# A change to a kernel

A Trainium2 kernel in raw Bass. Each change is traced through the code before it is run; then its result is given, and at the end why.

## The inputs

The reference program's inputs, by name, type and shape:

~~~text
x: float32 [32, 32, 256]
itok_B_1_198: int32 [32]
itok_B_0_7: int32 [32]
L0_cond_weights: float32 [200, 32, 32]
L0_ffn_ln1_w: float32 [256]
L0_ffn_ln2_w: float32 [256]
L0_ffn_wq: float32 [256, 2048]
L0_ffn_wk: float32 [256, 512]
L0_ffn_wv: float32 [256, 512]
L0_ffn_wo: float32 [2048, 256]
L0_ffn_gate_w: float32 [32, 256]
L0_ffn_bias_e: float32 [32]
L0_ffn_weg: float32 [32, 256, 128]
L0_ffn_weu: float32 [32, 256, 128]
L0_ffn_wed: float32 [32, 128, 256]
L0_ffn_wsg: float32 [256, 128]
L0_ffn_wsu: float32 [256, 128]
L0_ffn_wsd: float32 [128, 256]
L1_cond_weights: float32 [8, 32, 32]
L1_ffn_U: float32 [8, 256, 64]
L1_ffn_V: float32 [8, 64, 256]
L1_ffn_W1: float32 [256, 256]
L1_ffn_b1: float32 [256]
L1_ffn_W2: float32 [256, 8]
L1_ffn_b2: float32 [8]
~~~

## The kernel

This version passes the check below. Parts that the changes do not touch are left out, as marked.

~~~python
import numpy as np
import concourse.bass as bass
from concourse import mybir
from contextlib import ExitStack
B, S, H = 32, 32, 256
TOK = B * S
P = 128
NT = TOK // P
BT = P // S
HC = H // P
HQ, HKV, D = 16, 4, 128
GQ = HQ // HKV
NPAIR = HKV // 2
FR = D // 2
NC = 2
CT = NT // NC
CW = TOK // NC
E, K, I = 32, 4, 128
# ... lines 19 to 21 left out
MOE_TILES = TOK * K // P + E
# ... lines 23 to 35 left out
C_PART = C_ROW0 + E
C_PMOD = C_PART + 1
C_TOK = C_PMOD + 1
C_END = C_TOK + NT
# ... lines 40 to 56 left out
def build(nc, x, cond0, cond1, w_cond0, w_cond1, consts, ln1, ln2, wq, wk, wv, wo, gate, bias_e,
          weg, weu, wed, wsg, wsu, wsd, u_t, v_t, w1, b1, w2, b2, out):
    F32, BF16, I32, U32 = mybir.dt.float32, mybir.dt.bfloat16, mybir.dt.int32, mybir.dt.uint32
    ALU, ACT, AX = mybir.AluOpType, mybir.ActivationFunctionType, mybir.AxisListType.X
    ctx = ExitStack()
    with ctx:
        def sb(name, shape, dt=F32):
            return ctx.enter_context(nc.sbuf_tensor(name, shape, dt))
        def sem(name):
            return ctx.enter_context(nc.semaphore(name))
        cst = sb("cst", [P, C_END])
# ... lines 68 to 75 stand in the diff
        ss = sb("ss", [P, NT])
        rs = sb("rs", [P, 3, CT])
        gate_sb = sb("gate_sb", [P, HC, E])
        bias_sb = sb("bias_sb", [P, E])
# ... lines 80 to 92 left out
        rank = sb("rank", [P, NT, E])
# ... lines 94 to 112 left out
        arena = sb("arena", [P, sum(sizes.values())])
# ... lines 114 to 125 left out
        q_sb = part("q").rearrange("p (u e b j s) -> p u e b j s", u=2, e=2, b=CT * BT, j=GQ)
        k_sb = part("k").rearrange("p (u e b g s) -> p u e b g s", u=2, e=2, b=CT * BT, g=2)
        v_sb = part("v").rearrange("p (i n) -> p i n", i=CT)
        pr = part("pr").rearrange("p (n i s b k) -> p n i s b k", n=2, i=2, s=2, b=BT)
        prT = part("prT").rearrange("p (n i s q) -> p n i s q", n=2, i=2, s=2)
        oT = part("oT").rearrange("p (h t) -> p h t", h=HQ)
        GU = E * HC * 2 * I
        wgu_sb = arena[:, 0:GU].rearrange("p (e c m n) -> p e c m n", e=E, c=HC, m=2)
        wed_sb = arena[:, GU:GU + E * H].rearrange("p (e n) -> p e n", e=E)
        GU_EARLY = starts["q"] // (HC * 2 * I)
        assert GU + E * H <= starts["pr"]
# ... lines 137 to 143 stand in the diff
            assert free[0] <= at
            return arena[:, free[0] - n:free[0]]
        xg = late(XB * H).rearrange("p (n t) -> p n t", n=XB)
        xgT = late(2 * H).rearrange("p (n c t) -> p n c t", n=2, c=HC)
# ... lines 148 to 160 left out
        x_again = late(NT * H).rearrange("p (i t) -> p i t", i=NT)
        ut_sb = late(KR // P * H).rearrange("p (m n) -> p m n", n=H)
        vt_sb = late(HC * KR).rearrange("p (c n) -> p c n", c=HC)
        w1_sb = late(HC * H).rearrange("p (c n) -> p c n", c=HC)
# ... lines 165 to 170 stand in the diff
        ps = ctx.enter_context(nc.psum_tensor("ps", [P, 8, 512], F32))
        ident = cst[:, C_IDENT:C_COS]
# ... lines 173 to 189 stand in the diff
        scores_filled = sem("scores_filled")
        scores_read = sem("scores_read")
        shifted = sem("shifted")
        exp_done = sem("exp_done")
        probs_ready = sem("probs_ready")
        probsT_filled = sem("probsT_filled")
        probsT_ready = sem("probsT_ready")
        pv_filled = sem("pv_filled")
        o_copied_act = sem("o_copied_act")
        o_copied_dve = sem("o_copied_dve")
        ld_router = sem("ld_router")
        ld_moe = sem("ld_moe")
        ld_again = sem("ld_again")
        ld_l1 = sem("ld_l1")
        x2s_ready = sem("x2s_ready")
        squares_done = sem("squares_done")
        logits_shifted = sem("logits_shifted")
        logits_exp = sem("logits_exp")
        chosen_ready = sem("chosen_ready")
        tri_ready = sem("tri_ready")
        shared_tanh = sem("shared_tanh")
# ... lines 211 to 243 left out
        vx_ready = sem("vx_ready")
        vxT_filled = sem("vxT_filled")
        vxT_ready = sem("vxT_ready")
        o_filled = sem("o_filled")
# ... lines 248 to 263 stand in the diff
        for job in jobs:
            who = "dve" if job[0] in DVE_JOBS else "act"
            count[who] += 1
            freed_by[job] = (dve_freed if who == "dve" else act_freed, count[who])
        def slot(job):
            n = place[job] % 2
            return ps[:, 2 * n:2 * n + 2, :]
        def wait_filled(eng, job):
# ... lines 272 to 278 stand in the diff
        def o_src(b):
            return ps[:, 4 + b, :].rearrange("p (i j q) -> p i j q", i=2, q=S)
# ... lines 281 to 292 stand in the diff
            sp.dma_start(wv_sb[:], wv).then_inc(ld_qkv, 16)
            sp.dma_start(wo_sb[:], wo).then_inc(ld_wo, 16)
            for dst, src in ((gate_sb[:], gate), (bias_sb[:], bias_e.broadcast_to([P, E])),
                             (ln2_sb[:], ln2.broadcast_to([P, H])), (wsg_sb[:], wsg), (wsu_sb[:], wsu), (wsd_sb[:], wsd)):
                sp.dma_start(dst, src).then_inc(ld_router, 16)
            sp.wait_ge(zeros_ready, 1)
            sp.dma_start(token_map.rearrange("(p a n) o -> p a (n o)", p=P, n=P),
                         zeros_i[:, None, :].broadcast_to([P, E * TOK // P // P, P])).then_inc(map_cleared, 16)
            x_rows = xd.rearrange("(i p) t -> p i t", p=P)
            sp.wait_ge(x2s_ready, 1)
            sp.dma_start(x_rows[:, 0:CT, :], xs[:, 0:CT, :]).then_inc(xn_stored, 16)
            sp.wait_ge(rope_done, len(ropes))
            for e0, e1 in ((0, GU_EARLY), (GU_EARLY, E)):
                if e0:
                    sp.wait_ge(scores_filled, 2 * len(units))
                for m, w in enumerate((weg, weu)):
                    sp.dma_start(wgu_sb[:, e0:e1, :, m, :], w[:, e0:e1]).then_inc(ld_moe, 16)
            sp.wait_ge(pv_filled, 2 * len(units))
            sp.dma_start(wed_sb, wed).then_inc(ld_moe, 16)
            sp.wait_ge(x2s_ready, 2)
            sp.dma_start(x_rows[:, CT:NT, :], xs[:, CT:NT, :]).then_inc(xn_stored, 16)
            sp.wait_ge(*freed_by["wo", 1])
            sp.dma_start(x_again, x.rearrange("(i b) c t -> (b c) i t", b=BT)).then_inc(ld_again, 16)
            for dst, src in ((ut_sb, u_t), (vt_sb, v_t), (w1_sb, w1), (b1_sb, b1), (w2_sb, w2),
                             (b2_sb, b2.broadcast_to([P, NSUB]))):
                sp.dma_start(dst, src).then_inc(ld_l1, 16)
            def store_y(n, k):
                sp.wait_ge(y_copied, n + 1)
                sp.dma_start(yd[bass.ds(n * P, P), :], ye[:, k, :]).then_inc(y_stored[k], 16)
            with sp.Fori(0, MOE_TILES // XB) as g:
                for k in range(XB):
                    store_y(g * XB + k, k)
            o_t = out.rearrange("(i b) c t -> i (b c) t", b=BT)
            for i in range(NT):
                sp.wait_ge(final_ready, i + 1)
                sp.dma_start(o_t[i], h_sb[:, i, :]).then_inc(stored, 16)
# ... lines 329 to 340 stand in the diff
                u = units.index((c, g))
                pool.wait_ge(rope_prod, n + 1)
                if u >= 2:
                    pool.wait_ge(scores_filled, 2 * (u - 1))
                a = rope_c[:, n % 2].rearrange("p e (b s) -> p e b s", s=S)
                b = rope_s[:, n % 2].rearrange("p e (b s) -> p e b s", s=S)
                if kind == "k":
                    for s in range(2):
                        lanes = slice(FR * s, FR * s + FR)
                        last = nc.gpsimd.tensor_tensor(k_sb[lanes, u % 2, :, :, s, :], a[lanes], b[lanes], ALU.add)
# ... lines 351 to 357 left out
            for c in range(NC):
                pool.wait_ge(rows_ready, c + 1)
                for i in range(c * CT, (c + 1) * CT):
                    for k in range(K):
                        pool.indirect_dma_start(out=token_map, out_offset=bass.IndirectOffsetOnAxis(ap=row_i[:, i, k:k + 1], axis=0),
                                                in_=tok_i[:, i:i + 1], in_offset=None).then_inc(scattered, 16)
            pool.wait_ge(blocks_ready, 1)
            pool.wait_ge(scattered, 16 * NT * K)
            pool.indirect_dma_start(out=tile_tok_i[0:MOE_TILES, :], out_offset=None,
                                    in_=token_map.rearrange("(a n) o -> a (n o)", n=P),
                                    in_offset=bass.IndirectOffsetOnAxis(ap=block_i[0:MOE_TILES, :], axis=0)).then_inc(map_gathered, 16)
            pool.wait_ge(tables_ready, 1)
            pool.wait_ge(xn_stored, 32)
            for n in range(MOE_TILES):
                if n >= XB:
                    pool.wait_ge(x_filled, n - XB + 1)
                pool.indirect_dma_start(out=xg[:, n % XB, :], out_offset=None, in_=xd,
                                        in_offset=bass.IndirectOffsetOnAxis(ap=src_i[:, n:n + 1], axis=0)
# ... lines 376 to 378 left out
            for i in range(NT):
                if i >= 2:
                    pool.wait_ge(combined, i - 1)
                for k in range(K):
                    pool.indirect_dma_start(out=yg[:, i % 2, k, :], out_offset=None, in_=yd,
                                            in_offset=bass.IndirectOffsetOnAxis(ap=slot_i[:, i, k:k + 1], axis=0)
# ... lines 385 to 401 stand in the diff
                last.then_inc(act_freed, 1)
            def copy_v(c):
                for n in range(CT // 2):
                    wait_filled(act, ("v", c, n))
                    nc.scalar.activation(v_sb[:, 2 * n:2 * n + 2, :], slot(("v", c, n)), ACT.Copy).then_inc(act_freed, 1)
# ... lines 407 to 410 left out
            def copy_probsT(u):
                for s in range(2):
                    act.wait_ge(probsT_filled, 2 * u + s + 1)
                    nc.scalar.activation(prT[:, s], ps[:, 6 + s, :].rearrange("p (i k t) -> p i k t", i=2, k=2),
                                         ACT.Copy).then_inc(probsT_ready, 1)
            def copy_o(u):
                c, g = units[u]
                for n in range(2):
                    act.wait_ge(pv_filled, 2 * u + n + 1)
# ... lines 420 to 425 stand in the diff
            copy_o(0)
            exps(1)
            copy_probsT(1)
            copy_o(1)
            copy_v(1)
            exps(2)
            def squares(c):
                act.wait_ge(dve_freed, freed_by["wo", c][1])
                for i in range(c * CT, (c + 1) * CT):
                    last = nc.scalar.activation(xs[:, i, :], h_sb[:, i, :], ACT.Square, accum_out=ss[:, i:i + 1])
                last.then_inc(squares_done, 1)
            def router(c):
                wait_filled(act, ("x2T", c))
                nc.scalar.activation(xT[:, :, c * CW:(c + 1) * CW], slot(("x2T", c)), ACT.Copy).then_inc(act_freed, 1)
# ... lines 440 to 442 left out
                wait_filled(act, ("shared_gu", c))
                if c:
                    act.wait_ge(ring_filled, place["shared_y", c - 1] + 1)
                nc.scalar.activation(sh[:], slot(("shared_gu", c))[:, 0, :], ACT.Tanh, scale=0.5).then_inc(shared_tanh, 1)
# ... lines 447 to 455 left out
            def copy_x(n, k, first):
# ... lines 457 to 459 left out
                nc.scalar.activation(xgT[:, k % 2], ps[:, k % 2, 0:H].rearrange("p (c t) -> p c t", c=HC),
                                     ACT.Copy).then_inc(x_copied, 1)
            def tanh(n, k, first):
# ... lines 463 to 465 left out
                nc.scalar.activation(th[:, k % 2], ps[:, 2 + k % 2, 0:I], ACT.Tanh, scale=0.5).then_inc(tanh_done, 1)
            def copy_y(n, k, first):
# ... lines 468 to 470 left out
                nc.scalar.activation(ye[:, k, :], ps[:, 6 + k % 2, 0:H], ACT.Copy).then_inc(y_copied, 1)
# ... lines 472 to 498 left out
            for i in range(NT):
                act.wait_ge(z_filled, i + 1)
                nc.scalar.activation(zT[:, i % 2], ps[:, 0, 0:H].rearrange("p (c t) -> p c t", c=HC), ACT.Copy).then_inc(z_copied, 1)
                if i:
                    act.wait_ge(vxT_filled, i)
                    nc.scalar.activation(vxT[:, (i - 1) % 2], ps[:, 5, :].rearrange("p (m t) -> p m t", t=P),
                                         ACT.Copy).then_inc(vxT_ready, 1)
# ... lines 506 to 510 left out
                nc.scalar.activation(al[:, i % 2, 1], al[:, i % 2, 0], ACT.Exp, accum_out=al[:, i % 2, 3, 1:2]).then_inc(alpha_exp, 1)
            act.wait_ge(vxT_filled, NT)
            nc.scalar.activation(vxT[:, (NT - 1) % 2], ps[:, 5, :].rearrange("p (m t) -> p m t", t=P), ACT.Copy).then_inc(vxT_ready, 1)
        @block.vector
        def _(dve):
            step = [0]
            def link(ins):
                step[0] += 1
                ins.then_inc(dve_step, 1)
                dve.wait_ge(dve_step, step[0])
            def rsqrt_mean(c, v, y, t):
                link(nc.vector.tensor_scalar(v, ss[:, c * CT:(c + 1) * CT], 1.0 / H, EPS, ALU.mult, ALU.add))
                link(nc.vector.tensor_scalar(y.bitcast(I32), v.bitcast(I32), -0.5, RSQRT_SEED, ALU.mult, ALU.add))
                for _ in range(3):
# ... lines 525 to 549 stand in the diff
                if n >= 2:
                    dve.wait_ge(rope_done, n - 1)
                y = slot(job).rearrange("p e (b s) -> p e b s", s=S)
                shape = [P, 2, CW // S, S]
                nc.vector.tensor_tensor(rope_c[:, n % 2].rearrange("p e (b s) -> p e b s", s=S), y,
                                        cosT[:, None, None, :].broadcast_to(shape), ALU.mult)
                ins = nc.vector.tensor_tensor(rope_s[:, n % 2].rearrange("p e (b s) -> p e b s", s=S), y[:, ::-1],
                                              sinT[:, :, None, :].broadcast_to(shape), ALU.mult)
                ins.then_inc(dve_freed, 1)
                dve.wait_ge(dve_freed, freed_by[job][1])
# ... lines 560 to 570 left out
            def softmax_norm(u):
                for n in range(2):
# ... lines 573 to 575 left out
                    nc.vector.tensor_tensor(rows_of(n), rows_of(n), st[:, n, 2, :, None].broadcast_to([P, CT * BT, S]),
                                            ALU.mult).then_inc(probs_ready, 1)
            def copy_o(u):
                c, g = units[u]
                for n in range(2):
                    dve.wait_ge(pv_filled, 2 * u + n + 1)
                    for b in range(2, BT):
                        last = nc.vector.tensor_copy(o_dst(g, n, b), o_src(b))
                    last.then_inc(o_copied_dve, 1)
            def residual(c):
                wait_filled(dve, ("wo", c))
                hc = h_sb[:, c * CT:(c + 1) * CT, :]
# ... lines 588 to 594 stand in the diff
                rsqrt_mean(c, v, y, t)
                for i in range(CT):
                    n = c * CT + i
                    last = nc.vector.scalar_tensor_tensor(out=xs[:, n, :], in0=h_sb[:, n, :], scalar=y[:, i:i + 1],
                                                          in1=ln2_sb[:], op0=ALU.mult, op1=ALU.mult)
                last.then_inc(x2s_ready, 1)
            def router_shift(c):
                wait_filled(dve, ("logits", c))
                y = slot(("logits", c))[:, 0, 0:CT * E].rearrange("p (i e) -> p i e", e=E)
# ... lines 604 to 606 left out
                ins.then_inc(dve_freed, 1)
                dve.wait_ge(dve_freed, freed_by["logits", c][1])
                dve.sem_inc(logits_shifted, 1)
            def router_choose(c):
# ... lines 611 to 628 left out
                with nc.allow_low_precision(reason="sums of flags are 0 or 1"):
                    nc.vector.tensor_reduce(chosen[:, tiles, :], picked[:, tiles].rearrange("p i k e -> p i e k"),
                                            AX, ALU.add).then_inc(chosen_ready, 1)
# ... lines 632 to 639 left out
            def shared_hidden(c):
# ... lines 641 to 643 left out
                nc.vector.scalar_tensor_tensor(out=sh[:], in0=sh[:], scalar=0.5, in1=y[:, 1, :],
                                               op0=ALU.mult, op1=ALU.mult).then_inc(dve_freed, 1)
            def rows(c):
                tiles = slice(c * CT, (c + 1) * CT)
                wait_filled(dve, ("rank", c))
                y = slot(("rank", c))[:, 0, 0:CT * E].rearrange("p (i e) -> p i e", e=E)
                link(nc.vector.tensor_copy(rank[:, tiles, :], y))
                link(nc.vector.tensor_tensor(row_of[:, tiles, :], rank[:, tiles, :],
                                             cst[:, None, C_ROW0:C_PART].broadcast_to([P, CT, E]), ALU.add))
                link(nc.vector.tensor_tensor(tmp_ke[:], picked[:, tiles], row_of[:, tiles, None, :].broadcast_to([P, CT, K, E]), ALU.mult))
                link(nc.vector.tensor_reduce(row_f[:, tiles, :], tmp_ke[:], AX, ALU.add))
                nc.vector.tensor_copy(row_i[:, tiles, :], row_f[:, tiles, :]).then_inc(rows_ready, 1)
                if c == 0:
                    dve.sem_inc(dve_freed, 1)
            def tile_tables():
                n_e, c_e, cum, first, done, t = (tab[:, m] for m in range(6))
                link(nc.vector.tensor_copy(n_e, slot(("rank", 1))[:, 1, 0:E]))
                dve.sem_inc(dve_freed, 1)
# ... lines 662 to 667 left out
                tile, mine, before, block = (col[:, m:m + 1] for m in range(4))
# ... lines 669 to 674 left out
                nc.vector.scalar_tensor_tensor(out=block_i[:], in0=mine, scalar=float(TOK // P), in1=block,
                                               op0=ALU.mult, op1=ALU.add).then_inc(blocks_ready, 1)
# ... lines 677 to 687 left out
                wait_filled(dve, ("table", 0))
                y = slot(("table", 0))[:, 0, :]
                link(nc.vector.tensor_copy(expert_of[:], y[0:1, M:2 * M]))
                nc.vector.tensor_copy(src_i[:], y[:, 0:M]).then_inc(dve_freed, 1)
                dve.wait_ge(dve_freed, freed_by["table", 0][1])
                dve.sem_inc(tables_ready, 1)
            def shared_add(c):
                wait_filled(dve, ("shared_y", c))
# ... lines 696 to 705 stand in the diff
            nc.vector.tensor_copy(tri[:], cst[:, C_TRI:C_IOTA]).then_inc(tri_ready, 1)
            for job in qk_jobs(0, 0):
                rope(job)
            softmax_shift(0)
            for n, job in enumerate(qk_jobs(0, 1)):
                rope(job)
# ... lines 712 to 715 left out
            for n, job in enumerate(qk_jobs(1, 0)):
# ... lines 717 to 722 left out
            for n, job in enumerate(qk_jobs(1, 1)):
                rope(job)
# ... lines 725 to 727 left out
                    second_norm(0)
            copy_o(2)
            softmax_shift(3)
            router_shift(0)
# ... lines 732 to 748 stand in the diff
                nc.vector.scalar_tensor_tensor(out=ga[:, k % 2], in0=th[:, k % 2], scalar=1.0, in1=g,
                                               op0=ALU.add, op1=ALU.mult).then_inc(ga_made, 1)
                dve.wait_ge(ga_made, n + 1)
                if not first:
                    dve.wait_ge(h_filled, n - 1)
                nc.vector.tensor_tensor(hm[:, k % 2], ga[:, k % 2], u, ALU.mult).then_inc(h_made, 1)
            def copy_h(n, k, first):
# ... lines 756 to 758 left out
                nc.vector.tensor_copy(hmT[:, k % 2], ps[:, 4 + k % 2, 0:P]).then_inc(h_copied, 1)
# ... lines 760 to 783 left out
            def finish(i):
                dve.wait_ge(o_filled, i + 1)
                nc.vector.tensor_tensor(h_sb[:, i, :], ps[:, 6 + i % 2, 0:H], h_sb[:, i, :], ALU.add).then_inc(final_ready, 1)
            combine(0)
            for i in range(NT):
# ... lines 789 to 799 left out
                link(nc.vector.tensor_scalar(a[:, 2], a[:, 1], a[:, 3, 2:3], None, ALU.mult))
                dve.wait_ge(vx_filled, i + 1)
                nc.vector.tensor_tensor(vx[:, i % 2].rearrange("p (k r) -> p k r", r=R),
                                        ps[:, 2 + i % 2, :].rearrange("p (k r) -> p k r", r=R),
                                        a[:, 2, :, None].broadcast_to([P, NSUB, R]), ALU.mult).then_inc(vx_ready, 1)
                if i:
                    finish(i - 1)
            finish(NT - 1)
        @block.tensor
        def _(pe):
            def claim(job):
# ... lines 811 to 835 stand in the diff
                            w = wk_sb[:, hc, g, e, :] if job[0] == "k" else wq_sb[:, hc, g, job[3], e, :]
# ... lines 837 to 842 stand in the diff
                    for n in range(2):
                        i = c * CT + 2 * job[2] + n
                        for hc in range(HC):
                            last = nc.tensor.matmul(slot(job)[:, n, :], xT[:, hc, i * P:(i + 1) * P], wv_sb[:, hc, :],
                                                    start=(hc == 0), stop=(hc == HC - 1))
                    last.then_inc(ring_filled, 1)
            def scores(u):
                pe.wait_ge(rope_done, (u + 1) * (GQ + 1))
                if u:
                    pe.wait_ge(o_copied_act, 2 * u)
                for n in range(2):
                    bank = ps[:, 4 + n, :].rearrange("p (i s b k) -> p i b s k", i=2, s=2, b=BT)
                    for i in range(2):
                        for b in range(BT):
                            blk = (2 * n + i) * BT + b
                            for e in range(2):
                                last = nc.tensor.matmul(bank[:, i, b], q_sb[:, u % 2, e, blk].rearrange("p j q -> p (j q)"),
# ... lines 860 to 867 stand in the diff
                        pe.wait_ge(o_copied_dve, 2 * u)
                    for i in range(2):
                        for s in range(2):
# ... lines 871 to 892 stand in the diff
                pe.wait_ge(o_copied_dve, 4 * (c + 1))
                if c == 0:
                    pe.wait_ge(ld_wo, 16)
                y = slot(("wo", c)).rearrange("p b (i t) -> p (b i) t", t=H)
                for i in range(CT):
                    for h in range(HQ):
# ... lines 899 to 919 stand in the diff
                for i in range(CT):
                    for hc in range(HC):
                        last = nc.tensor.transpose(slot(("x2T", c))[:, hc, i * P:(i + 1) * P],
                                                   xs[:, c * CT + i, hc * P:(hc + 1) * P], ident)
                last.then_inc(ring_filled, 1)
            def router(c):
                pe.wait_ge(act_freed, freed_by["x2T", c][1])
                if c == 0:
                    pe.wait_ge(ld_router, 16 * 6)
                claim(("logits", c))
# ... lines 930 to 932 left out
                        last = nc.tensor.matmul(slot(("logits", c))[:, 0, i * E:(i + 1) * E], xT[:, hc, n * P:(n + 1) * P],
                                                gate_sb[:, hc, :], start=(hc == 0), stop=(hc == HC - 1))
# ... lines 935 to 938 left out
                        last = nc.tensor.matmul(slot(("shared_gu", c))[:, m, :], w[:, hc, :], xT[:, hc, c * CW:(c + 1) * CW],
                                                start=(hc == 0), stop=(hc == HC - 1))
                last.then_inc(ring_filled, 1)
            def ranks(c):
                claim(("rank", c))
                pe.wait_ge(chosen_ready, c + 1)
                if c == 0:
                    pe.wait_ge(tri_ready, 1)
                for i in range(CT):
                    n = c * CT + i
                    y = slot(("rank", c))[:, 0, i * E:(i + 1) * E]
                    last = nc.tensor.matmul(y, tri[:], chosen[:, n, :], start=True, stop=(n == 0))
                    for m in range(n):
                        last = nc.tensor.matmul(y, ones[:], chosen[:, m, :], start=False, stop=(m == n - 1))
                if c == NC - 1:
                    for m in range(NT):
                        last = nc.tensor.matmul(slot(("rank", c))[:, 1, 0:E], ones[:], chosen[:, m, :],
                                                start=(m == 0), stop=(m == NT - 1))
                last.then_inc(ring_filled, 1)
            def shared_out(c):
                claim(("shared_y", c))
                pe.wait_ge(*freed_by["shared_gu", c])
                y = slot(("shared_y", c)).rearrange("p b (i t) -> p (b i) t", t=H)
# ... lines 962 to 973 stand in the diff
            claim(("table", 0))
            pe.wait_ge(tile_tok_ready, 1)
            M = MOE_TILES
            nc.tensor.transpose(slot(("table", 0))[:, 0, 0:M], tile_tok[0:M], ident[0:M, 0:M])
            nc.tensor.transpose(slot(("table", 0))[0:1, 0, M:2 * M], col[0:M, 1:2], ident[0:M, 0:M]).then_inc(ring_filled, 1)
            shared_out(1)
            pe.wait_ge(ld_moe, 16 * 5)
            pe.wait_ge(*freed_by["shared_y", 1])
# ... lines 982 to 1003 left out
            def transpose_h(n, k, first):
# ... lines 1005 to 1007 left out
                nc.tensor.transpose(ps[:, 4 + k % 2, 0:P], hm[:, k % 2], ident).then_inc(h_filled, 1)
            def down(n, k, first):
# ... lines 1010 to 1013 left out
                nc.tensor.matmul(ps[:, 6 + k % 2, 0:H], hmT[:, k % 2], w, start=True, stop=True).then_inc(y_filled, 1)
# ... lines 1015 to 1048 left out
            gate_up(n, 3, False)
            transpose_h(n - 1, 2, False)
            down(n - 2, 1, False)
            transpose_h(n, 3, False)
            down(n - 1, 2, False)
            down(n, 3, False)
            pe.wait_ge(ld_l1, 16 * 6)
            pe.wait_ge(y_copied, MOE_TILES)
            def transpose_vx(i):
                pe.wait_ge(vx_ready, i + 1)
                for m in range(KR // P):
                    last = nc.tensor.transpose(ps[:, 5, m * P:(m + 1) * P], vx[:, i % 2, m * P:(m + 1) * P], ident)
                last.then_inc(vxT_filled, 1)
            def low_rank_out(i):
                pe.wait_ge(vxT_ready, i + 1)
                if i >= 2:
                    pe.wait_ge(final_ready, i - 1)
                for m in range(KR // P):
                    last = nc.tensor.matmul(ps[:, 6 + i % 2, 0:H], vxT[:, i % 2, m, :], ut_sb[:, m, :],
# ... lines 1068 to 1104 left out
def layout(a):
    def g(name):
        return np.asarray(a[name])
    def feat(w, n):
        return w.reshape(HC, P, n).transpose(1, 0, 2)
# ... lines 1110 to 1117 stand in the diff
        "wv": feat(g("L0_ffn_wv"), HKV * D),
        "wo": g("L0_ffn_wo").reshape(HQ, D, H).transpose(1, 0, 2),
        "gate": feat(g("L0_ffn_gate_w").T, E), "bias_e": g("L0_ffn_bias_e").reshape(1, E),
        "weg": g("L0_ffn_weg").reshape(E, HC, P, I).transpose(2, 0, 1, 3),
        "weu": g("L0_ffn_weu").reshape(E, HC, P, I).transpose(2, 0, 1, 3),
        "wed": g("L0_ffn_wed").transpose(1, 0, 2),
        "wsg": feat(g("L0_ffn_wsg"), I), "wsu": feat(g("L0_ffn_wsu"), I), "wsd": g("L0_ffn_wsd"),
        "u_t": g("L1_ffn_U").transpose(0, 2, 1).reshape(KR // P, P, H).transpose(1, 0, 2),
        "v_t": feat(g("L1_ffn_V").reshape(KR, H).T, KR),
        "w1": feat(g("L1_ffn_W1"), H), "b1": g("L1_ffn_b1").reshape(HC, P).T,
# ... lines 1128 to 1140 left out
~~~

## The check

Each version is built for the chip and then run in the instruction-level simulator with its race detector on. The run must end, and the outputs must be finite and agree with the reference within bounds. A version can fail by a data race, a semaphore race, a deadlock, NaN or inf, wrong values, a read of memory that it has not written, or a refusal by the build. The simulator fills memory that was never written with NaN and refuses most reads of bytes that still belong to an earlier tile.

## Change 1, to the kernel above

~~~diff
--- before.py
+++ after.py
@@ -68,8 +68,7 @@
         h_sb = sb("h_sb", [P, NT, H])
         xs = sb("xs", [P, NT, H])
         xT = sb("xT", [P, HC, TOK])
-        cond_sb = sb("cond_sb", [P, 2, NT], I32)
-        cidx = sb("cidx", [P, 2, NT], I32)
+        subj = sb("subj", [B, 2], I32)
         wbd = sb("wbd", [P, 2, NT, P])
         ln1_sb = sb("ln1_sb", [P, HC])
         ln2_sb = sb("ln2_sb", [P, H])
@@ -137,7 +136,7 @@
         st = sb("st", [P, 2, 3, CT * BT])
         XB = 4
         x_first = arena[:, starts["oT"]:starts["oT"] + NT * H].rearrange("p (i t) -> p i t", i=NT)
-        wst = arena[:, starts["oT"] + NT * H:starts["oT"] + NT * (H + 2 * S)].rearrange("p (m i s) -> p m i s", m=2, s=S)
+        mix = arena[0:B, starts["oT"] + NT * H:starts["oT"] + NT * H + 2 * S * S].rearrange("b (m n) -> b m n", m=2)
         free = [starts["pr"]]
         def late(n):
             free[0] += n
@@ -165,6 +164,7 @@
         b1_sb = late(HC)
         w2_sb = late(HC * NSUB).rearrange("p (c n) -> p c n", c=HC)
         b2_sb = late(NSUB)
+        mixd = nc.dram_tensor("mixing", (2, B, S * S), F32, kind="Internal").ap()
         xd = nc.dram_tensor("normed_tokens", (TOK, H), F32, kind="Internal").ap()
         token_map = nc.dram_tensor("token_map", (E * TOK, 1), I32, kind="Internal").ap()
         yd = nc.dram_tensor("expert_out", (MOE_TILES * P, H), F32, kind="Internal").ap()
@@ -173,17 +173,19 @@
         cosT = cst[:, C_COS:C_SIN]
         sinT = cst[:, C_SIN:C_MASK].rearrange("p (e s) -> p e s", e=2)
         mask = cst[:, C_MASK:C_TRI]
+        ld_subj = sem("ld_subj")
         ld_first = sem("ld_first")
+        ld_x = sem("ld_x")
         ld_qkv = sem("ld_qkv")
         ld_wo = sem("ld_wo")
-        cidx_ready = sem("cidx_ready")
-        wst_loaded = [sem(f"wst_loaded{m}") for m in range(2)]
-        wbd_ready = sem("wbd_ready")
+        mix_stored = [sem(f"mix_stored{m}") for m in range(2)]
+        mix_gathered = [sem(f"mix_gathered{m}") for m in range(2)]
+        wbd_zeroed = sem("wbd_zeroed")
+        wbd_ready = [sem(f"wbd_ready{m}") for m in range(2)]
         ring_filled = sem("ring_filled")
         act_freed = sem("act_freed")
         dve_freed = sem("dve_freed")
         dve_step = sem("dve_step")
-        xs_ready = sem("xs_ready")
         k_zeroed = sem("k_zeroed")
         rope_prod = sem("rope_prod")
         rope_done = sem("rope_done")
@@ -248,16 +250,15 @@
         final_ready = sem("final_ready")
         stored = sem("stored")
         units = [(c, g) for c in range(NC) for g in range(NPAIR)]
-        DVE_JOBS = ("k", "q", "wo", "logits", "shared_gu", "rank", "table", "shared_y")
-        jobs = [("cond", c) for c in range(NC)] + [("xT", c) for c in range(NC)]
+        DVE_JOBS = ("cond", "k", "q", "wo", "logits", "shared_gu", "rank", "table", "shared_y")
+        jobs = [("cond", 0), ("cond", 1), ("xT", 0)]
         def qk_jobs(c, g):
             return [("k", c, g)] + [("q", c, g, j) for j in range(GQ)]
         def v_jobs(c):
             return [("v", c, n) for n in range(CT // 2)]
-        jobs += qk_jobs(0, 0) + v_jobs(0) + qk_jobs(0, 1) + qk_jobs(1, 0) + v_jobs(1)
-        jobs += [("wo", 0)] + qk_jobs(1, 1) + [("x2T", 0), ("logits", 0), ("shared_gu", 0), ("wo", 1)]
-        jobs += [("rank", 0), ("shared_y", 0), ("x2T", 1), ("logits", 1), ("shared_gu", 1), ("rank", 1)]
-        jobs += [("table", 0), ("shared_y", 1)]
+        jobs += qk_jobs(0, 0) + [("xT", 1)] + v_jobs(0) + qk_jobs(0, 1) + qk_jobs(1, 0) + v_jobs(1)
+        jobs += [("wo", 0)] + qk_jobs(1, 1) + [("x2T", 0), ("logits", 0), ("shared_gu", 0), ("rank", 0), ("shared_y", 0)]
+        jobs += [("wo", 1), ("x2T", 1), ("logits", 1), ("shared_gu", 1), ("rank", 1), ("table", 0), ("shared_y", 1)]
         place = {job: n for n, job in enumerate(jobs)}
         freed_by = {}
         count = {"act": 0, "dve": 0}
@@ -272,7 +273,6 @@
             eng.wait_ge(ring_filled, place[job] + 1)
         ropes = [job for job in jobs if job[0] in ("k", "q")]
         rope_no = {job: n for n, job in enumerate(ropes)}
-        N_FIRST = 3 + 2 * BT
         def o_dst(g, n, b):
             heads = oT[:, 2 * g * GQ:2 * (g + 1) * GQ, :]
             return heads.rearrange("p j (n i b q) -> p n b i j q", n=2, b=BT, q=S)[:, n, b]
@@ -281,12 +281,10 @@
         block = ctx.enter_context(nc.Block())
         @block.sync
         def _(sp):
+            sp.dma_start(subj[:, 0:1], cond0).then_inc(ld_subj, 16)
+            sp.dma_start(subj[:, 1:2], cond1).then_inc(ld_subj, 16)
+            sp.dma_start(x_first, x.rearrange("(i b) c t -> (b c) i t", b=BT)).then_inc(ld_x, 16)
             sp.dma_start(cst[:], consts).then_inc(ld_first, 16)
-            for m, cond in enumerate((cond0, cond1)):
-                for q in range(BT):
-                    sp.dma_start(cond_sb[S * q:S * q + S, m, :],
-                                 cond[q:q + 1, :].broadcast_to([S, NT])).then_inc(ld_first, 16)
-            sp.dma_start(x_first, x.rearrange("(i b) c t -> (b c) i t", b=BT)).then_inc(ld_first, 16)
             sp.dma_start(ln1_sb[:], ln1).then_inc(ld_first, 16)
             sp.dma_start(wk_sb[:], wk).then_inc(ld_qkv, 16)
             sp.dma_start(wq_sb[:], wq).then_inc(ld_qkv, 16)
@@ -329,12 +327,11 @@
             sp.wait_ge(stored, 16 * NT)
         @block.gpsimd
         def _(pool):
-            pool.wait_ge(cidx_ready, 1)
+            pool.wait_ge(ld_subj, 32)
             for m, w in enumerate((w_cond0, w_cond1)):
-                for i in range(NT):
-                    pool.indirect_dma_start(out=wst[:, m, i, :], out_offset=None, in_=w,
-                                            in_offset=bass.IndirectOffsetOnAxis(ap=cidx[:, m, i:i + 1], axis=0)
-                                            ).then_inc(wst_loaded[m], 16)
+                pool.indirect_dma_start(out=mix[:, m, :], out_offset=None, in_=w,
+                                        in_offset=bass.IndirectOffsetOnAxis(ap=subj[:, m:m + 1], axis=0)
+                                        ).then_inc(mix_gathered[m], 16)
             pool.wait_ge(k_zeroed, 1)
             for n, job in enumerate(ropes):
                 kind, c, g = job[:3]
@@ -385,17 +382,25 @@
                                             ).then_inc(picked_up[i % 2], 16)
         @block.scalar
         def _(act):
+            act.wait_ge(wbd_zeroed, 1)
+            for m in range(2):
+                act.wait_ge(mix_gathered[m], 16)
+                act.dma_start(mixd[m], mix[:, m, :]).then_inc(mix_stored[m], 16)
+                act.wait_ge(mix_stored[m], 16)
+                rows = mixd[m].rearrange("(i q) (c d) -> q c i d", q=BT, c=S)
+                for q in range(BT):
+                    act.dma_start(wbd[S * q:S * q + S, m, :, S * q:S * q + S], rows[q]).then_inc(wbd_ready[m], 16)
             for c in range(NC):
                 wait_filled(act, ("cond", c))
                 y = slot(("cond", c)).rearrange("p b (i t) -> p (b i) t", t=H)
                 for i in range(CT):
-                    nc.scalar.activation(xs[:, c * CT + i, :], y[:, i, :], ACT.Square,
-                                         accum_out=ss[:, c * CT + i:c * CT + i + 1])
-                nc.scalar.activation(h_sb[:, c * CT:(c + 1) * CT, :], y, ACT.Copy).then_inc(act_freed, 1)
-            for c in range(NC):
+                    last = nc.scalar.activation(xs[:, c * CT + i, :], y[:, i, :], ACT.Square,
+                                                accum_out=ss[:, c * CT + i:c * CT + i + 1])
+                last.then_inc(squares_done, 1)
+            def copy_xT(c):
                 wait_filled(act, ("xT", c))
                 if c == 0:
-                    act.wait_ge(ld_first, 16 * N_FIRST)
+                    act.wait_ge(ld_first, 32)
                 for hc in range(HC):
                     last = nc.scalar.activation(xT[:, hc, c * CW:(c + 1) * CW], slot(("xT", c))[:, hc, :], ACT.Copy,
                                                 scale=ln1_sb[:, hc:hc + 1])
@@ -420,6 +425,8 @@
                     for b in range(2):
                         last = nc.scalar.activation(o_dst(g, n, b), o_src(b), ACT.Copy)
                     last.then_inc(o_copied_act, 1)
+            copy_xT(0)
+            copy_xT(1)
             copy_v(0)
             exps(0)
             copy_probsT(0)
@@ -525,25 +532,18 @@
                     link(nc.vector.scalar_tensor_tensor(out=t, in0=y, scalar=-0.5, in1=y, op0=ALU.mult, op1=ALU.mult))
                     link(nc.vector.tensor_tensor(t, t, v, ALU.mult))
                     link(nc.vector.scalar_tensor_tensor(out=y, in0=t, scalar=1.5, in1=y, op0=ALU.add, op1=ALU.mult))
-            nc.vector.memset(wbd[:], 0.0)
+            nc.vector.memset(wbd[:], 0.0).then_inc(wbd_zeroed, 1)
             nc.vector.memset(k_sb[:], 0.0).then_inc(k_zeroed, 1)
-            dve.wait_ge(ld_first, 16 * N_FIRST)
-            nc.vector.tensor_scalar(cidx[:], cond_sb[:], float(S), cst[:, C_PMOD:C_PMOD + 1],
-                                    ALU.mult, ALU.add).then_inc(cidx_ready, 1)
-            for m in range(2):
-                dve.wait_ge(wst_loaded[m], 16 * NT)
-                for q in range(BT):
-                    last = nc.vector.tensor_copy(wbd[S * q:S * q + S, m, :, S * q:S * q + S], wst[S * q:S * q + S, m])
-                last.then_inc(wbd_ready, 1)
-                if m == 0:
-                    for c in range(NC):
-                        dve.wait_ge(act_freed, freed_by["cond", c][1])
-                        v, y, t = rs[:, 0], rs[:, 1], rs[:, 2]
-                        rsqrt_mean(c, v, y, t)
-                        for i in range(CT):
-                            n = c * CT + i
-                            last = nc.vector.tensor_scalar(xs[:, n, :], h_sb[:, n, :], y[:, i:i + 1], None, ALU.mult)
-                        last.then_inc(xs_ready, 1)
+            for c in range(NC):
+                wait_filled(dve, ("cond", c))
+                nc.vector.tensor_copy(h_sb[:, c * CT:(c + 1) * CT, :], slot(("cond", c)).rearrange("p b (i t) -> p (b i) t", t=H))
+                v, y, t = rs[:, 0], rs[:, 1], rs[:, 2]
+                dve.wait_ge(squares_done, c + 1)
+                rsqrt_mean(c, v, y, t)
+                for i in range(CT):
+                    n = c * CT + i
+                    last = nc.vector.tensor_scalar(xs[:, n, :], h_sb[:, n, :], y[:, i:i + 1], None, ALU.mult)
+                last.then_inc(dve_freed, 1)
             def rope(job):
                 n = rope_no[job]
                 wait_filled(dve, job)
@@ -588,7 +588,7 @@
                 y = slot(("wo", c)).rearrange("p b (i t) -> p (b i) t", t=H)
                 nc.vector.tensor_tensor(hc, y, hc, ALU.add).then_inc(dve_freed, 1)
             def second_norm(c):
-                dve.wait_ge(squares_done, c + 1)
+                dve.wait_ge(squares_done, NC + c + 1)
                 if c == 0:
                     dve.wait_ge(ld_router, 16 * 6)
                 v, y, t = rs[:, 0], rs[:, 1], rs[:, 2]
@@ -696,10 +696,6 @@
                 hc = h_sb[:, c * CT:(c + 1) * CT, :]
                 ins = nc.vector.tensor_tensor(hc, slot(("shared_y", c)).rearrange("p b (i t) -> p (b i) t", t=H), hc, ALU.add)
                 ins.then_inc(dve_freed, 1)
-                dve.wait_ge(dve_freed, freed_by["shared_y", c][1])
-                if c == 0:
-                    dve.wait_ge(ld_again, 16)
-                link(nc.vector.tensor_tensor(hc, hc, x_again[:, c * CT:(c + 1) * CT, :], ALU.add))
             nc.vector.memset(ones[:], 1.0)
             nc.vector.memset(zeros_i[:], 0).then_inc(zeros_ready, 1)
             nc.vector.tensor_copy(tok_i[:], cst[:, C_TOK:C_END]).then_inc(tok_ready, 1)
@@ -732,17 +728,20 @@
             softmax_norm(3)
             shared_hidden(0)
             router_choose(0)
+            rows(0)
             copy_o(3)
+            shared_add(0)
             residual(1)
             second_norm(1)
-            rows(0)
-            shared_add(0)
             router_shift(1)
             router_choose(1)
             shared_hidden(1)
             rows(1)
             tile_tables()
             shared_add(1)
+            dve.wait_ge(dve_freed, freed_by["shared_y", 1][1])
+            dve.wait_ge(ld_again, 16)
+            link(nc.vector.tensor_tensor(h_sb[:], h_sb[:], x_again, ALU.add))
             def hidden(n, k, first):
                 dve.wait_ge(tanh_done, n + 1)
                 g, u = ps[:, 2 + k % 2, 0:I], ps[:, 2 + k % 2, I:2 * I]
@@ -811,25 +810,29 @@
                 n = place[job]
                 if n >= 2:
                     pe.wait_ge(*freed_by[jobs[n - 2]])
-            pe.wait_ge(wbd_ready, 1)
-            pe.wait_ge(ld_first, 16 * N_FIRST)
+            pe.wait_ge(wbd_ready[0], 16 * BT)
+            pe.wait_ge(ld_x, 16)
             for c in range(NC):
                 claim(("cond", c))
                 y = slot(("cond", c)).rearrange("p b (i t) -> p (b i) t", t=H)
                 for i in range(CT):
                     last = nc.tensor.matmul(y[:, i, :], wbd[:, 0, c * CT + i, :], x_first[:, c * CT + i, :], start=True, stop=True)
                 last.then_inc(ring_filled, 1)
-            for c in range(NC):
+            def transpose_first(c):
                 claim(("xT", c))
-                pe.wait_ge(xs_ready, c + 1)
+                if c == 0:
+                    pe.wait_ge(ld_first, 32)
+                pe.wait_ge(*freed_by["cond", c])
                 for i in range(CT):
                     for hc in range(HC):
                         last = nc.tensor.transpose(slot(("xT", c))[:, hc, i * P:(i + 1) * P],
                                                    xs[:, c * CT + i, hc * P:(hc + 1) * P], ident)
                 last.then_inc(ring_filled, 1)
-            def project_qk(c, g):
+            def project_qk(c, g, before=None):
                 pe.wait_ge(act_freed, freed_by["xT", c][1])
-                for job in qk_jobs(c, g):
+                for n, job in enumerate(qk_jobs(c, g)):
+                    if n == GQ and before is not None:
+                        transpose_probs(before)
                     claim(job)
                     for e in range(2):
                         for hc in range(HC):
@@ -837,6 +840,9 @@
                             last = nc.tensor.matmul(slot(job)[:, e, :], w, xT[:, hc, c * CW:(c + 1) * CW],
                                                     start=(hc == 0), stop=(hc == HC - 1))
                     last.then_inc(ring_filled, 1)
+                if before is not None:
+                    attend(before, 0)
+                    attend(before, 1)
             def project_v(c):
                 for job in v_jobs(c):
                     claim(job)
@@ -860,8 +866,7 @@
                                                         k_sb[:, u % 2, e, blk].rearrange("p s k -> p (s k)"),
                                                         start=(e == 0), stop=(e == 1))
                     last.then_inc(scores_filled, 1)
-            def attend(u):
-                c, g = units[u]
+            def transpose_probs(u):
                 for n in range(2):
                     pe.wait_ge(probs_ready, 2 * u + n + 1)
                     if u and n == 0:
@@ -871,22 +876,23 @@
                             last = nc.tensor.transpose(ps[:, 6 + n, (2 * i + s) * P:(2 * i + s + 1) * P],
                                                        pr[:, n, i, s].rearrange("p b k -> p (b k)"), ident)
                     last.then_inc(probsT_filled, 1)
-                for n in range(2):
-                    if n == 0:
-                        pe.wait_ge(probsT_ready, 2 * u + 2)
-                        pe.wait_ge(act_freed, freed_by["v", c, CT // 2 - 1][1])
-                    else:
-                        pe.wait_ge(o_copied_act, 2 * u + 1)
-                        pe.wait_ge(o_copied_dve, 2 * u + 1)
-                    for i in range(2):
-                        for s in range(2):
-                            kv = 2 * g + s
-                            for b in range(BT):
-                                rows = slice(S * b, S * b + S)
-                                last = nc.tensor.matmul(ps[:, 4 + b, (2 * i + s) * P:(2 * i + s + 1) * P],
-                                                        v_sb[rows, 2 * n + i, kv * D:(kv + 1) * D],
-                                                        prT[rows, n, i, s, :], start=True, stop=True)
-                    last.then_inc(pv_filled, 1)
+            def attend(u, n):
+                c, g = units[u]
+                if n == 0:
+                    pe.wait_ge(probsT_ready, 2 * u + 2)
+                    pe.wait_ge(act_freed, freed_by["v", c, CT // 2 - 1][1])
+                else:
+                    pe.wait_ge(o_copied_act, 2 * u + 1)
+                    pe.wait_ge(o_copied_dve, 2 * u + 1)
+                for i in range(2):
+                    for s in range(2):
+                        kv = 2 * g + s
+                        for b in range(BT):
+                            rows = slice(S * b, S * b + S)
+                            last = nc.tensor.matmul(ps[:, 4 + b, (2 * i + s) * P:(2 * i + s + 1) * P],
+                                                    v_sb[rows, 2 * n + i, kv * D:(kv + 1) * D],
+                                                    prT[rows, n, i, s, :], start=True, stop=True)
+                last.then_inc(pv_filled, 1)
             def project_o(c):
                 claim(("wo", c))
                 pe.wait_ge(o_copied_act, 4 * (c + 1))
@@ -899,21 +905,6 @@
                         last = nc.tensor.matmul(y[:, i, :], oT[:, h, i * P:(i + 1) * P], wo_sb[:, h, :],
                                                 start=(h == 0), stop=(h == HQ - 1))
                 last.then_inc(ring_filled, 1)
-            pe.wait_ge(ld_qkv, 48)
-            project_qk(0, 0)
-            project_v(0)
-            scores(0)
-            project_qk(0, 1)
-            attend(0)
-            scores(1)
-            project_qk(1, 0)
-            project_v(1)
-            attend(1)
-            scores(2)
-            project_o(0)
-            project_qk(1, 1)
-            attend(2)
-            scores(3)
             def transpose_second(c):
                 claim(("x2T", c))
                 pe.wait_ge(x2s_ready, c + 1)
@@ -962,12 +953,28 @@
                 for i in range(CT):
                     last = nc.tensor.matmul(y[:, i, :], sh[:, i * P:(i + 1) * P], wsd_sb[:], start=True, stop=True)
                 last.then_inc(ring_filled, 1)
+            transpose_first(0)
+            pe.wait_ge(ld_qkv, 48)
+            project_qk(0, 0)
+            transpose_first(1)
+            project_v(0)
+            scores(0)
+            project_qk(0, 1, before=0)
+            scores(1)
+            project_qk(1, 0, before=1)
+            project_v(1)
+            scores(2)
+            project_o(0)
+            project_qk(1, 1, before=2)
+            scores(3)
             transpose_second(0)
             router(0)
-            attend(3)
+            transpose_probs(3)
+            ranks(0)
+            attend(3, 0)
+            shared_out(0)
+            attend(3, 1)
             project_o(1)
-            ranks(0)
-            shared_out(0)
             transpose_second(1)
             router(1)
             ranks(1)
@@ -1110,8 +1117,8 @@
     wq = g("L0_ffn_wq").reshape(HC, P, NPAIR, 2, GQ, FR, 2).transpose(1, 0, 2, 4, 6, 3, 5)
     wk = g("L0_ffn_wk").reshape(HC, P, NPAIR, 2, FR, 2).transpose(1, 0, 2, 5, 3, 4)
     return {
-        "x": g("x"), "cond0": g("itok_B_1_198").reshape(NT, BT).T, "cond1": g("itok_B_0_7").reshape(NT, BT).T,
-        "w_cond0": g("L0_cond_weights").reshape(-1, S), "w_cond1": g("L1_cond_weights").reshape(-1, S),
+        "x": g("x"), "cond0": g("itok_B_1_198").reshape(B, 1), "cond1": g("itok_B_0_7").reshape(B, 1),
+        "w_cond0": g("L0_cond_weights").reshape(-1, S * S), "w_cond1": g("L1_cond_weights").reshape(-1, S * S),
         "consts": constants(),
         "ln1": g("L0_ffn_ln1_w").reshape(HC, P).T, "ln2": g("L0_ffn_ln2_w").reshape(1, H),
         "wq": wq.reshape(P, HC, NPAIR, GQ, 2, P), "wk": wk.reshape(P, HC, NPAIR, 2, P),
~~~

### Trace

1. Hunks, in order.
 - Buffers: `cond_sb`, `cidx` out; `subj` [32, 2] in; `wst` becomes `mix` [32, 2, 1024] in the `oT` part; DRAM `mixd` added.
 - Semaphores: `ld_subj`, `ld_x`, `mix_stored[m]`, `mix_gathered[m]`, `wbd_zeroed` in. `wbd_ready` becomes a list. `xs_ready`, `cidx_ready`, `wst_loaded` out.
 - Jobs: `cond` moves to DVE. `("xT", 1)` follows the first q/k group. `rank 0` and `shared_y 0` precede `wo 1`.
 - SP loads, Pool gathers, and ACT DMAs that fill `wbd`.
 - ACT squares and `copy_xT`; DVE copy of PSUM to `h_sb`; `squares_done` threshold `NC + c + 1`.
 - `x_again` added once at the end; DVE and PE orders changed; `attend` split; host layouts reshaped.

2. Gather. Two DMAs raise `ld_subj` to 32 and Pool waits for 32, the full total. Each gather brings 32 rows of 1024 floats into `mix[:, m, :]`, one row per batch. `mix` starts 2048 floats into `oT` and ends at 4096; `oT` holds 16 * 512 = 8192, so it fits. `x_first` occupies the first 2048, so they are disjoint. ACT waits for `mix_gathered[m]` 16, stores, and waits for `mix_stored[m]` 16 before reading `mixd[m]`. The DRAM write therefore lands before its read.

3. Block-diagonal fill. For q = 0..3, `rows[q]` is [c=32, i=8, d=32], and the destination `wbd[32q:32q+32, m, :, 32q:32q+32]` is [32, 8, 32]. Batch `i*4+q` goes to tile i, block q, which matches `(i b) c t`. The memset is ordered first by `wbd_zeroed`. Each `wbd_ready[m]` climbs to 64.

4. Who waits for the fill? PE has `pe.wait_ge(wbd_ready[0], 16 * BT)`, which is 64 and covers all four DMAs of m = 0. Is there a wait on `wbd_ready[1]`? No printed line has one. Could it stand in an omitted line? Omitted lines are unchanged, and before the change `wbd_ready` was a single semaphore, so an omitted line could not have indexed it. An omitted `pe.wait_ge(wbd_ready, 2)` would now hand over a list, and would have needed an edit. So the four DMAs that fill `wbd[:, 1]` increment a semaphore that nothing waits on.

5. Did the old code need such a wait? There, m = 1 was filled by `nc.vector.tensor_copy(wbd[...])` on DVE, ahead of every rope. Any later increment on a compute instruction of DVE, whose queue is strict FIFO, covered it for PE. Now the writer is a DMA. ACT issues `act.dma_start(wbd[...], rows[q])` and moves on to `wait_filled(act, ("cond", 0))`. The Trainium skill (DMA: Bandwidth & Descriptors) says that only the full completion increment shows that the data has landed. Later ACT increments show only that the DMAs were issued. Does `mix_stored[1]` help? It belongs to the store before them, so it does not.

6. Is `wbd[:, 1]` read? It is filled from `w_cond1`, the `L1_cond_weights`, and the second layer has to mix tokens with it. The matmul is in omitted PE lines, but `wbd` is the only holder of these weights left in SBUF: `mix` is overwritten by `oT`. PE's read thus has no path from the DMA completion. In simulated time the data lands long before, so the values would be right; the missing edge is what a race detector reports.

7. First-layer PSUM. DVE does `nc.vector.tensor_copy(h_sb[...], slot(("cond", c)))` and ACT does Square on the same slot, both after `wait_filled` alone. Slot 0 is banks 0-1 and slot 1 is banks 2-3. Is there an order between them? DVE's wait on `squares_done` comes after its copy, and nothing makes ACT wait for the copy. For c = 0, ACT is probably still in the m = 1 mixing DMAs when DVE copies. For c = 1, DVE spends the Newton chain first. So overlap is unlikely in time but not excluded. The Trainium skill (PSUM) says two engines on one bank and quadrant collide, reads against reads included. This is a second, independent conflict.

8. `xs` and `ss`. ACT squares into `xs`, and DVE overwrites after `squares_done` c + 1. PE transposes after `dve_freed` c + 1, attached to the last `tensor_scalar`. That same increment frees the slot, and ACT's read is covered through `squares_done`. In layer order `squares_done` reaches 2 here and 3 and 4 in `squares(0)` and `squares(1)`; `NC + c + 1` gives 3 and 4.

9. Ring counts. Jobs: cond 0, cond 1, xT 0 at places 0-2, q/k group at 3-7, xT 1 at 8, v at 9-10. PE issues in that order. ACT frees xT 0, xT 1, then v, matching `jobs`. On DVE the tail is logits 0, shared_gu 0, rank 0, shared_y 0, wo 1, logits 1, shared_gu 1, rank 1, table, shared_y 1. The program has `router_shift(0)`, `shared_hidden(0)`, `rows(0)`, `shared_add(0)`, `residual(1)` and so on in that order. The counts match.

10. Attention tail. PE: `transpose_probs(3)`, `ranks(0)`, `attend(3, 0)`, `shared_out(0)`, `attend(3, 1)`. DVE: `softmax_norm(3)`, `shared_hidden(0)`, `router_choose(0)`, `rows(0)`, `copy_o(3)`. `ranks(0)` needs `chosen_ready` 1, which precedes `rows(0)`. `attend(3, 1)` needs `o_copied_dve` 7, from the first half of `copy_o(3)`, whose input is `attend(3, 0)`. `wo 1` claims after rank 0 is freed by `rows(0)`. No cycle appears here.

11. Earlier groups: `transpose_probs(before)` now precedes the last q job (n = 4). DVE must run `softmax_norm(before)` before that rope. Its place is in omitted lines 712-727, so a cycle can be neither shown nor excluded there.

12. `x_again`: the load waits for `wo 1` freed, after all `oT` reads. DVE waits for `ld_again` 16 and for its own `shared_y 1` before the add over all 8 tiles. This holds.

13. Weighing. The unawaited DMA fill of `wbd[:, 1]` is missing on every schedule: four DMA writes with no completion edge to the second layer's matmul. The unordered ACT and DVE reads of the `cond` banks stand earlier in the program, but depend on timing or on how read pairs are judged. Both belong to the same class. The remaining doubt is the placement in step 11, which could give a hang. The forecast is a data race.

Verdict before the run: it fails with a data race (chance of passing: 10 in 100).

### Result

The version failed with a data race.

~~~text
PsumBankConflict: PSUM bank conflict (core 0): Activation READ(ps) and the earlier DVE READ(ps) both use PSUM bank 0, partitions 0-31, and nothing orders them: the earlier instruction is DVE instruction #3 and engine Activation is only synchronized with DVE instructions through #1.
Prior Instruction I-1012 : DVE TensorCopy wait:S[ring_filled]>=1 out=[dt.float32@h_sb_set:[[2048, 128], [1, 1024]]] in=[dt.float32@ps_set:[[4096, 128], [1, 1024]]] 
Current Instruction I-706 : ACT Activation wait:S[ring_filled]>=1 out=[dt.float32@xs_set:[[2048, 128], [1, 256]], dt.float32@ss_set:[[8, 128], [1, 1]]] in=[dt.float32@ps_set:[[4096, 128], [1, 256]], 0, 1, 0] func=ActivationFunctionType.Square 
~~~

## Trying a fix

Step 7 found it: DVE `tensor_copy` #3 and ACT's Square both read bank 0 after `ring_filled` 1; ACT knows DVE only through #1. The copy must follow `squares_done`. Two DMA edges are missing too: `wbd_ready[1]` for PE (step 4), `ld_first` for DVE's `cst` copies.

~~~diff
--- before.py
+++ after.py
@@ -537,7 +537,7 @@
             for c in range(NC):
                 wait_filled(dve, ("cond", c))
+                dve.wait_ge(squares_done, c + 1)
                 nc.vector.tensor_copy(h_sb[:, c * CT:(c + 1) * CT, :], slot(("cond", c)).rearrange("p b (i t) -> p (b i) t", t=H))
                 v, y, t = rs[:, 0], rs[:, 1], rs[:, 2]
-                dve.wait_ge(squares_done, c + 1)
                 rsqrt_mean(c, v, y, t)
                 for i in range(CT):
@@ -699,4 +699,5 @@
             nc.vector.memset(ones[:], 1.0)
             nc.vector.memset(zeros_i[:], 0).then_inc(zeros_ready, 1)
+            dve.wait_ge(ld_first, 32)
             nc.vector.tensor_copy(tok_i[:], cst[:, C_TOK:C_END]).then_inc(tok_ready, 1)
             nc.vector.tensor_copy(tri[:], cst[:, C_TRI:C_IOTA]).then_inc(tri_ready, 1)
@@ -956,4 +957,5 @@
             transpose_first(0)
             pe.wait_ge(ld_qkv, 48)
+            pe.wait_ge(wbd_ready[1], 16 * BT)
             project_qk(0, 0)
             transpose_first(1)
~~~

Each DVE copy now follows all ACT Squares of its slot. The added waits take full totals, 32 for `ld_first` and 64 for `wbd_ready[1]`, whose DMAs are issued without waiting for DVE's `cst` copies or PE's projections, so no cycle arises from them. The left-out placement of `softmax_norm` before the last rope of a group, and left-out overlays in `arena`, could still hide a fault. A pass is likelier than not. Chance of passing: 77 in 100.

The patched version passed the check.

The run confirms the patch as a whole, in the simulator and not on a chip; the `ld_first` and `wbd_ready[1]` waits were not tested alone. The fault is cured. "The copy must follow `squares_done`" is too strong: ACT waiting for the copy would also order the pair. Given up is the copy's overlap with ACT's m = 1 DMA waits and Squares. The PE wait guesses at a left-out reader of `wbd[:, 1]`.

## Why change 1 failed

The rule that decides is the one in the Trainium skill on PSUM: reads by two engines on one bank and quadrant at the same time are a collision too, mostly with wrong data and with status 1004. A wait by both readers on PE's increment orders neither after the other. Before the change ACT alone read the `cond` slots and wrote `h_sb`, and DVE waited for `act_freed`. A chip is harmed only when the reads overlap in time, which the failing code does not prevent.

The trace in hindsight. Step 7 named the reported pair, the missing order and the PSUM rule. Step 13 then ranked it second, saying it would "depend on timing or on how read pairs are judged"; the check reported it from the missing order alone.

ACT issues the unawaited fill of `wbd[:, 1]` (steps 4 to 6) ahead of the Square that the message names, but the first run stopped there, before the second layer that would read it. That reader is in left-out lines, and the patched version adds the wait, so no run shows whether that fill alone would have failed the check.

The trace missed that DVE reads `cst` for `tok_i` and `tri` after its `ld_first` wait was removed; the patched version adds one. Step 11 rested on left-out lines; the patched version leaves that order as it was and its run ended, which settles the doubt of a hang.

To carry over. When a change gives a PSUM slot a second reader on another engine, look for an order from one reader to the other, by a semaphore between them or a chain of waits. A wait by both on the producer orders neither, and two reads of one bank and quadrant by different engines conflict when nothing orders them.
